# A change to a kernel

A Trainium2 kernel in raw Bass. Each change is traced through the code before it is run; then its result is given, and at the end why.

## The inputs

From the reference program:

~~~python
kernel_name = 'mk_xattn_ffn_d1_seqx_r4_7d3f17'
~~~

The reference program's inputs, by name, type and shape:

~~~text
x: float32 [2, 512, 1024]
ctx_4096: float32 [2, 1024, 1024]
L0_xattn_Wq: float32 [1024, 4096]
L0_xattn_Wk: float32 [1024, 1024]
L0_xattn_Wv: float32 [1024, 1024]
L0_xattn_Wo: float32 [4096, 1024]
L0_xattn_q_norm_w: float32 [128]
L0_xattn_k_norm_w: float32 [128]
L0_ffn_A: float32 [64, 16, 1024]
L0_ffn_B: float32 [64, 1024, 16]
L0_ffn_Wr: float32 [64, 1024]
~~~

## The kernel

This version passes the check below. Parts that the changes do not touch are left out, as marked.

~~~python
import concourse.bass as bass
from concourse import mybir
from contextlib import ExitStack
F32 = mybir.dt.float32
F32R = mybir.dt.float32r
F16 = mybir.dt.float16
ACT = mybir.ActivationFunctionType
ALU = mybir.AluOpType
AX = mybir.AxisListType
P = 128
NB = 2
SQ = 512
SC = 1024
SK = SC + SQ
D = 1024
DC = D // P
HEADS = 32
KVH = 8
DH = 128
GRP = HEADS // KVH
QT = SQ // P
KT = SK // P
CW = 512
HPC = CW // DH
# ... lines 25 to 29 left out
GATE_SCALE = 32.0 / RANK
def split_matmul(nc, out, w_hi, w_lo, x_hi, x_lo, start, stop):
    nc.tensor.matmul(out, w_hi, x_hi, start=start, stop=False)
# ... lines 33 to 39 stand in the diff
    PIECE = DC * CTX_PIECE
    WROWS = PIECE // CW
    WP = DC // WROWS
    CP = SC // CTX_PIECE
    CT = SC // P
    RU = 6
    LAG_E = 3
    LO_PARTS = 2
    SPECIAL = 3
    SCALE = 2.0 ** 12
    TINY = 1e-30
    with ExitStack() as ctx:
        def sb(name, shape, dt=F32):
            return ctx.enter_context(nc.sbuf_tensor(name, shape, dt))
        def sem(name):
            return sems.enter_context(nc.semaphore(name))
# ... lines 56 to 59 left out
        kvx_hi = sb("kvx_hi", [P, DC, SQ], F32R)
        kvx_lo = sb("kvx_lo", [P, DC, SQ], F32R)
        w_hi = sb("w_hi", [P, 2, DC, CW], F32R)
        w_lo = sb("w_lo", [P, 2, DC, CW], F32R)
# ... lines 64 to 71 stand in the diff
        ss = sb("ss", [P, 2, 3, HPC])
        wn = sb("wn", [P, DH])
        wst = sb("wst", [P, 3])
        eps = sb("eps_a", [P, 2])
        ps_u = ctx.enter_context(nc.psum_tensor("ps_u", [P, RU, CW], F32))
# ... lines 77 to 86 left out
        s_unit = sem("a_unit")
        s_sq = sem("a_sq")
        s_ssum = sem("a_ssum")
        s_sqrt = sem("a_sqrt")
        s_rs = sem("a_rs")
        s_kn = sem("a_kn")
# ... lines 93 to 99 stand in the diff
        s_lnv = sem("a_lnv")
        s_lnq = sem("a_lnq")
        s_lnr = sem("a_lnr")
# ... lines 103 to 107 left out
        UNITS = []
# ... lines 109 to 118 left out
        NU = len(UNITS)
# ... lines 120 to 122 left out
        COLUMN = [0] * NCHUNK
        for b, kind, c, t, ch in UNITS:
            COLUMN[ch] = {"k": c, "v": NKV + c, "q": 2 * NKV + c}[kind]
        NORMED = [u for u in range(NU) if UNITS[u][1] != "v"]
# ... lines 127 to 132 stand in the diff
        SPREAD_AT = {2: 0, 4: 1, 7: 2, 9: 3, B1 - 2: 4, B1: 5, B1 + 3: 6, B1 + 5: 7}
        ITEMS = [("w", 0, 0, -1), ("c", 0, 0, -1), ("w", 0, 1, -1), ("c", 0, 1, 0), ("c", 0, 2, 1), ("c", 0, 3, 3),
                 ("w", 1, 0, 5), ("w", 1, 1, 6)]
        CTX_WITH = [2 * NKV + 1 + 2 * p for p in range(CP)]
# ... lines 137 to 141 left out
        SPLIT_AT = {}
# ... lines 143 to 151 left out
        def split_target(i):
            kind, n, p, _ = ITEMS[i]
# ... lines 154 to 163 left out
        def wait_split(eng, i):
            if i < SPECIAL:
                eng.wait_ge(s_flo, 2 * (i + 1))
            else:
                eng.wait_ge(s_lo, LO_PARTS * (i + 1 - SPECIAL))
# ... lines 169 to 177 stand in the diff
                if kind == "w":
                    src = w_view[:, p * WROWS:(p + 1) * WROWS, COLUMN[n] * CW:(COLUMN[n] + 1) * CW]
                else:
                    src = ctx_t[n].rearrange("(j p) t -> p j t", p=P)[:, :, p * CTX_PIECE:(p + 1) * CTX_PIECE]
                if i >= 2:
                    wait_split(sp, i - 2)
                sp.dma_start(stage[:, i % 2, :].rearrange("p (j n) -> p j n", j=src.shape[1]),
                             src).then_inc(s_stage[i % 2], 16)
# ... lines 186 to 196 left out
            for s in range(1, NU + 1):
# ... lines 198 to 201 left out
                if s - 1 in NTH:
                    n = NTH[s - 1]
                    sp.wait_ge(s_l16, n + 1)
                    if n >= 3:
# ... lines 206 to 211 stand in the diff
                        sp.wait_ge(sem, count)
                    for sem, count in stored([u for u in OUT if u < B1]):
                        sp.wait_ge(sem, count)
                    loads.first(sp)
        def gpsimd(pool):
            nc.gpsimd.memset(eps[:, 0:1], RMS_EPS / (SCALE * SCALE)).then_inc(s_eps, 1)
            nc.gpsimd.memset(eps[:, 1:2], LN_EPS).then_inc(s_eps, 1)
            nc.gpsimd.memset(ident[:, :], 0.0).then_inc(s_id, 1)
# ... lines 220 to 228 left out
        def tensor(pe):
            pe.wait_ge(s_id, 2)
            def product(u):
                b, kind, c, t, ch = UNITS[u]
                hi, lo, cols = tokens(t)
# ... lines 234 to 240 left out
                last.then_inc(s_unit, 1)
            for u in range(NU):
                b, kind, c, t, ch = UNITS[u]
# ... lines 244 to 246 left out
                    if t >= CT:
                        pe.wait_ge(s_xlo, 2 * (QT * b + t - CT + 1))
                if u >= RU:
# ... lines 250 to 255 stand in the diff
                    tt = SPREAD_AT[u]
                    pe.wait_ge(s_xn, tt + 1)
                    for e in range(2):
# ... lines 259 to 265 left out
        def scalar(act):
            for i, w in enumerate((q_norm, k_norm)):
                act.dma_start(kn[:, 0, i * DH:(i + 1) * DH], w.partition_broadcast(P)).then_inc(s_w, 16)
            def split_hi(i):
                kind, n, p, _ = ITEMS[i]
                hi, lo = split_target(i)
                act.wait_ge(s_stage[i % 2], 16 * (i // 2 + 1))
                if kind == "w" and n >= 2:
                    act.wait_ge(s_unit, FINAL[n - 2] + 1)
                if kind == "c" and n:
                    act.wait_ge(s_unit, CTX_LEFT + 1)
                for rws in cut(hi, 2):
                    nc.scalar.activation(hi[:, rws, :], raw_of(i, hi)[:, rws, :], ACT.Copy).then_inc(s_hi, 1)
            for i in range(SPECIAL):
# ... lines 280 to 291 stand in the diff
                heads = slice(c * HPC, (c + 1) * HPC)
                act.wait_ge(s_turn[n % 3], turned(n))
                for h in range(2):
                    place = k_s[heads, b, h, :, t * P:(t + 1) * P] if kind == "k" else \
# ... lines 296 to 313 stand in the diff
                early = [i for i in SPLIT_AT.get(s, []) if i < 2 * SPECIAL]
                for i in early:
                    split_hi(i)
                if s in NTH:
                    n = NTH[s]
                    act.wait_ge(s_unit, s + 1)
                    if n >= 2:
                        act.wait_ge(s_l16, n - 1)
                    nc.scalar.activation(kn[:, n % 2, :], ps_u[:, s % RU, :], ACT.Square).then_inc(s_sq, 1)
                if s - 1 in NTH:
                    n = NTH[s - 1]
                    act.wait_ge(s_kn, n + 1)
# ... lines 326 to 333 stand in the diff
                    n = NTH[s]
                    act.wait_ge(s_ssum, n + 1)
                    nc.scalar.activation(ss[:, n % 2, 1, :], ss[:, n % 2, 0, :], ACT.Sqrt, bias=eps[:, 0:1],
                                         scale=1.0 / (DH * SCALE * SCALE)).then_inc(s_sqrt, 1)
# ... lines 338 to 346 stand in the diff
                        act.wait_ge(s_unit, B1 - 2 * QT + tt + 1)
                    for e in range(2):
                        act.wait_ge(s_xtr, 2 * tt + e + 1)
                        nc.scalar.activation(
                            kvx_hi[:, e * HPC:(e + 1) * HPC, tt % QT * P:(tt % QT + 1) * P],
                            ps_x[:, e, :].rearrange("p (j t) -> p j t", j=HPC), ACT.Copy).then_inc(s_xhi, 1)
# ... lines 353 to 357 left out
        def vector(dve):
            for i in range(SPECIAL):
                hi, lo = split_target(i)
# ... lines 361 to 383 left out
            def normed(u):
# ... lines 385 to 388 left out
                if UNITS[u][1] == "q":
                    for h in range(HPC):
                        cols = slice(h * DH, (h + 1) * DH)
                        last = nc.vector.scalar_tensor_tensor(kn[:, n % 2, cols], ps_u[:, u % RU, cols],
                                                              ss[:, n % 2, 2, h:h + 1], wn[:, :], ALU.mult, ALU.mult)
                    last.then_inc(s_kn, 1)
                    return
                nc.vector.tensor_tensor(kn[:, n % 2, :].rearrange("p (h d) -> p h d", h=HPC),
# ... lines 397 to 407 stand in the diff
                    dve.wait_ge(s_hi, 2 * i + h + 1)
                    nc.vector.tensor_tensor(lo[:, rws, :], raw_of(i, hi)[:, rws, :], hi[:, rws, :].bitcast(F32),
                                            ALU.subtract).then_inc(s_lo, 1)
            LINKS = 2
            for s in range(NU + LAG_E):
                if s - 1 in NORM_AT:
                    tt = NORM_AT[s - 1]
                    dve.wait_ge(s_lnq, tt + 1)
                    nc.vector.reciprocal(ln_r[:, tt % 2, 1:2], ln_r[:, tt % 2, 0:1]).then_inc(s_lnr, 1)
                    dve.wait_ge(s_lnr, tt + 1)
                    nc.vector.tensor_scalar(xt[:, tt % 2, :], xt[:, tt % 2, :], ln_mv[:, tt % 2, 0:1],
                                            ln_r[:, tt % 2, 1:2], ALU.subtract, ALU.mult).then_inc(s_xn, 1)
                early = [i for i in SPLIT_AT.get(s, []) if i < 2 * SPECIAL]
                for i in early:
                    split_lo(i)
                if s in NTH:
                    variance(s)
# ... lines 425 to 431 stand in the diff
                if s in SPREAD_AT:
                    tt = SPREAD_AT[s]
                    for e in range(2):
                        dve.wait_ge(s_xhi, 2 * tt + e + 1)
                        dst = slice(tt % QT * P, (tt % QT + 1) * P)
                        nc.vector.tensor_tensor(
                            kvx_lo[:, e * HPC:(e + 1) * HPC, dst],
                            ps_x[:, e, :].rearrange("p (j t) -> p j t", j=HPC),
                            kvx_hi[:, e * HPC:(e + 1) * HPC, dst].bitcast(F32), ALU.subtract).then_inc(s_xlo, 1)
# ... lines 441 to 448 left out
    banks = {u % RU: OUT[u] + 1 for u in range(NU - RU, NU)}
    return stored(range(NU)), banks, (sync, gpsimd, tensor, scalar, vector)
class TokenNorm:
    NE = D // CW
    def __init__(self, nc, ctx, acc, y, ident):
        def sem(name):
            return ctx.enter_context(nc.semaphore(name))
        self.nc, self.acc, self.ident = nc, acc, ident
        self.y_hi = y[:, 0:DC * SQ].rearrange("p (j t) -> p j t", j=DC)
        self.y_lo = y[:, DC * SQ:2 * DC * SQ].rearrange("p (j t) -> p j t", j=DC)
        self.st = ctx.enter_context(nc.sbuf_tensor("n_st", [P, self.NE, 6], F32))
        self.mv = ctx.enter_context(nc.sbuf_tensor("n_mv", [P, 2], F32))
        self.r = ctx.enter_context(nc.sbuf_tensor("n_r", [P, 2], F32))
        self.s_link = sem("n_link")
        self.s_var = sem("n_var")
        self.s_root = sem("n_root")
        self.s_yn = sem("n_yn")
        self.s_xtr = sem("n_xtr")
        self.s_xhi = sem("n_xhi")
        self.s_xlo = sem("n_xlo")
    def norm_vector(self, dve, t, yn):
        nc, st, mv, r = self.nc, self.st, self.mv, self.r
# ... lines 471 to 505 left out
    def spread_vector(self, dve, t, banks):
        n = t % QT
        for e in range(self.NE):
            dve.wait_ge(self.s_xhi, self.NE * t + e + 1)
            rows, cols = slice(e * HPC, (e + 1) * HPC), slice(n * P, (n + 1) * P)
# ... lines 511 to 521 stand in the diff
        def take(arena, n):
            cuts[0] += n
            return arena[:, cuts[0] - n:cuts[0]]
# ... lines 525 to 534 stand in the diff
        self.k_s, self.v_s, self.q_s = k_s, v_s, q_s
# ... lines 536 to 541 stand in the diff
    def key(self, eng, g, b, c):
        eng.dma_start(self.k16[:, :, self.key_place(b, c), :],
                      self.k_s[bass.ds(g, 1), b, :, :, c * CW:(c + 1) * CW].rearrange("o l d t -> d (o l) t"))\
# ... lines 545 to 553 stand in the diff
            .then_inc(self.s_q[n % 2], 16)
    def first(self, eng):
        for c in range(self.NC):
            self.key(eng, 0, 0, c)
        for n in range(2):
# ... lines 559 to 565 stand in the diff
    TOPS = BODY // NCH
    HALF = BODY // NB
    LAG_S = 12
    LAG_MAX = LAG_S + 1
    LAG_EXP = LAG_S + 3
    LAG_HI = LAG_S + 4
# ... lines 572 to 579 stand in the diff
    UNIT = HALF // N_WO
    PARTS = (3, 3, 2, 2, 2)
    PACKED = 5
    WHALF = D // 2
    WO_FROM = (GRP - 1) * KT + LAG_OLO + 2
    W_LEAD = 3
    SCALE = 2.0 ** 15
    V_CHUNK = loads.VT
    with ExitStack() as ctx:
        def sb(name, shape, dt=F32):
# ... lines 590 to 597 stand in the diff
        w_raw = sb("w_raw", [P, CW])[:, :]
        oraw = sb("oraw", [P, SQ])[:, :]
        pt16 = sb("pt16", [P, 2, 2 * KT, SQ], F16)
        mx = small[:, 0:2 * NCH].rearrange("p (r c) -> p r c", r=2)
# ... lines 602 to 608 left out
        ps_o = ctx.enter_context(nc.psum_tensor("ps_o", [P, SQ], F32))
        ps_m = ctx.enter_context(nc.psum_tensor("ps_m", [P, CW], F32))
        s_acc = sem("b_acc")
        s_carry = sem("b_carry")
# ... lines 613 to 620 left out
        s_rs = sem("b_rs")
        s_ri = sem("b_ri")
        s_hi = sem("b_hi")
# ... lines 624 to 631 stand in the diff
        s_olo = sem("b_olo")
        s_wo = sem("b_wo")
        s_add = sem("b_add")
# ... lines 635 to 637 left out
        def exists(k, y):
            return not (isinstance(k, int) and (k == 0 and y < 0 or k == KVH and y >= 0))
        def tiles(k, y):
            return k * BODY + (BODY + y + 1)
        def tops(k, t, each=1):
            return k * (each * TOPS) + each * (TOPS + t + 1)
        def turned(k, t):
            return k * (8 * TOPS) + (8 * TOPS + 16 * (t // 2 + 1))
        def heads(k, n):
            return k * HB + (HB + n + 1)
        def units(k, v):
# ... lines 649 to 658 left out
        for b in range(NB):
            for u in range(N_WO):
                for c in range(len(PARTS)):
                    raw = WO_FROM + b * HALF + u * UNIT + c
# ... lines 663 to 683 left out
        yn = pt16[:, 0, 0:8, :].rearrange("p t q -> p (t q)").bitcast(F32).rearrange("p (r d) -> p r d", r=2)
        def last_units(k):
            return isinstance(k, int) and k == KVH
        def alternate(k, b):
# ... lines 688 to 695 stand in the diff
        def w_piece(k, s, ahead=0):
            for raw, i in W_AT.items():
                if (raw - ahead) % BODY == s:
                    back = (raw - ahead) // BODY
# ... lines 700 to 702 left out
        def stores_done(eng):
            for sem, count in stores:
                eng.wait_ge(sem, count)
        def sync(sp):
            sp.sem_inc(s_wst, 32 * GRP)
            for r in range(2):
                sp.sem_inc(s_thi[r], 8 * TOPS)
# ... lines 710 to 716 stand in the diff
                sp.dma_start(pt16[:, n % 2, half * KT:(half + 1) * KT, i * P:(i + 1) * P],
                             p16[:, t % 2, half, :], transpose=True).then_inc(done[t % 2], 16)
            def fetch(k, s):
                first = isinstance(k, int) and k == 0
                n = s // KT
                if exists(k, s) and s % KT == 5 and not (first and n < 2):
                    sp.wait_ge(s_score, tiles(k, (n - 1) * KT - 1))
                    loads.query(sp, k, n)
                for b in range(NB):
# ... lines 726 to 728 left out
                    if s == start + 2:
                        sp.wait_ge(s_score, tiles(k, start - HALF - 1))
                        loads.key(sp, k, b, 0)
                    if s == start + LAG_S - 1:
                        for c in range(1, NCH):
# ... lines 734 to 742 stand in the diff
                    sp.wait_ge(s_wlo, splits(k, i - 1 - back * 2 * GRP))
                    sp.dma_start(w_raw, wo[bass.ds(k * (GRP * DH) + (h * DH - back * GRP * DH), DH),
                                            half * WHALF:(half + 1) * WHALF]).then_inc(s_wst, 16)
            def run(k):
                for s in slots(k):
# ... lines 748 to 752 left out
                    if t is not None:
                        turn(k, t, 1, s_lo, s_tlo)
            stores_done(sp)
            sp.dma_start(acc[:, :, :], x.rearrange("(t p) d -> p t d", p=P)).then_inc(s_acc, 16)
# ... lines 757 to 788 stand in the diff
                        pool.wait_ge(s_ohi, heads(k, n))
                        nc.gpsimd.tensor_tensor(o_lo[:, b, h, :], oraw, o_hi(b, h).bitcast(F32),
                                                ALU.subtract).then_inc(s_olo, 1)
                    if w_piece(k, s):
                        back, i = w_piece(k, s)
                        half, h = divmod(i, GRP)
                        cols = slice(half * WHALF, (half + 1) * WHALF)
                        pool.wait_ge(s_wst, k * (32 * GRP) + 32 * GRP * (1 - back) + 16 * (i + 1))
                        pool.wait_ge(s_wo, units(k, (N_WO + GRP - 1 if half == 0 else NB * N_WO - 1)
# ... lines 798 to 807 left out
        def tensor(pe):
# ... lines 809 to 811 left out
            def run(k):
                for s in slots(k):
                    y = s - LAG_S
                    if exists(k, y):
# ... lines 816 to 818 left out
                        b, r = n % HB // GRP, n % 2
                        if e == 0:
                            pe.wait_ge(loads.s_q[r], k * (8 * HB) + 16 * (n // 2 + 1))
                        if i == 0 and n % GRP == 0:
# ... lines 823 to 828 stand in the diff
                                     k16[:, 0, kc, :], k16[:, 1, kc, :], True, True).then_inc(s_score, 1)
                    if wo_part(k, s):
                        v, b, u, z0, z1 = wo_part(k, s)
                        if z0 == 0:
                            if u == 0:
                                pe.wait_ge(s_olo, heads(k, v // N_WO * GRP + GRP - 1))
                            if b == 0 and u % GRP == 0:
                                back = 0 if v >= 0 else 1
                                pe.wait_ge(s_wlo, splits(k, u + GRP - 1 - back * 2 * GRP))
# ... lines 838 to 849 left out
                    y = s - LAG_V
                    if exists(k, y):
# ... lines 852 to 865 stand in the diff
            for k in range(1, KVH + 1):
                run(k)
        def scalar(act):
            act.sem_inc(s_exp, TOPS)
            act.sem_inc(s_rs, TOPS)
            act.sem_inc(s_hi, 2 * TOPS)
            act.sem_inc(s_oraw, HB)
            act.sem_inc(s_ohi, HB)
            nc.scalar.activation(first_exp, ident[:, 0:1], ACT.Exp)
            nc.scalar.activation(exp_scale, score_scale, ACT.Copy, scale=-1.0).then_inc(s_esc, 1)
            act.wait_ge(s_esc, 1)
            def run(k):
                for s in slots(k):
                    n = at(k, s, LAG_O)
                    if n is not None:
# ... lines 881 to 887 stand in the diff
                        whole = ps_s[:, t % 2, :, :].rearrange("p c q -> p (c q)")
                        nc.scalar.activation(whole, whole, ACT.Exp, bias=nm[:, t % 2:t % 2 + 1],
                                             scale=exp_scale, accum_out=rs[:, t % 2, 0:1]).then_inc(s_exp, 1)
# ... lines 891 to 894 left out
                    if t is not None:
                        act.wait_ge(s_ri, tops(k, t))
                        act.wait_ge(s_thi[t % 2], turned(k, t - 2))
                        for part in (slice(0, 1), slice(1, NCH)):
                            nc.scalar.activation(p16[:, t % 2, 0, part.start * CW:part.stop * CW],
                                                 ps_s[:, t % 2, part, :].rearrange("p c q -> p (c q)"), ACT.Copy,
                                                 scale=ri[:, t % 2:t % 2 + 1]).then_inc(s_hi, 1)
                    n = at(k, s, LAG_O)
                    if n is not None:
                        b, h = n % HB // GRP, n % GRP
                        if h == 0:
# ... lines 906 to 919 stand in the diff
                        norm.spread_scalar(act, SPREAD_AT[s], ps_s[:, 0, 0:2, :])
            run(0)
            for k in range(1, KVH + 1):
                run(k)
        def vector(dve):
            dve.sem_inc(s_max, NCH * TOPS)
            dve.sem_inc(s_nm, TOPS)
            dve.sem_inc(s_ri, TOPS)
            dve.sem_inc(s_lo, 2 * TOPS)
            dve.sem_inc(s_add, NB * N_WO)
            def low(k, t, part):
                nc.vector.scalar_tensor_tensor(
                    p16[:, t % 2, 1, part.start * CW:part.stop * CW],
                    ps_s[:, t % 2, part, :].rearrange("p c q -> p (c q)"), ri[:, t % 2:t % 2 + 1],
                    p16[:, t % 2, 0, part.start * CW:part.stop * CW], ALU.mult, ALU.subtract).then_inc(s_lo, 1)
            def largest(k, t, i):
                dve.wait_ge(s_score, tiles(k, t * NCH + i))
                nc.vector.reduce_max(mx[:, t % 2, i:i + 1], ps_s[:, t % 2, chunks(t // QT, t % QT)[i], :], AX.X)\
# ... lines 938 to 943 stand in the diff
                    if t is not None:
                        dve.wait_ge(s_rs, tops(k, t))
                        nc.vector.reciprocal(ri[:, t % 2:t % 2 + 1], rs[:, t % 2, 1:2]).then_inc(s_ri, 1)
                    if ahead is not None:
                        largest(k, ahead, 1)
                    if t is not None:
                        dve.wait_ge(s_hi, tops(k, t, 2) - 1)
                        dve.wait_ge(s_tlo[t % 2], turned(k, t - 2))
# ... lines 952 to 960 left out
                    if ahead is not None:
                        largest(k, ahead, 2)
                        dve.wait_ge(s_max, tops(k, ahead, NCH))
                        dve.wait_ge(s_exp, tops(k, ahead - 2))
                        nc.vector.tensor_scalar(nmx[:, ahead % 2, :], mx[:, ahead % 2, :], score_scale, None, ALU.mult,
                                                ALU.min, accum_out=nm[:, ahead % 2:ahead % 2 + 1]).then_inc(s_nm, 1)
                    if t is not None:
                        dve.wait_ge(s_hi, tops(k, t, 2))
# ... lines 969 to 975 stand in the diff
                        norm.spread_vector(dve, SPREAD_AT[s], ps_s[:, 0, 0:2, :])
            run(0)
            for k in range(1, KVH + 1):
                run(k)
    return sync, gpsimd, tensor, scalar, vector
def experts(nc, a_t, b_r, acc, ident, stage, hgw, arena_b, norm, s_wr, out):
    TOP = 8
# ... lines 983 to 985 left out
    NE = D // CW
    NV = QT * NE
    with ExitStack() as ctx:
        def sb(name, shape, dt=F32):
            return ctx.enter_context(nc.sbuf_tensor(name, shape, dt))
        def sem(name):
            return ctx.enter_context(nc.semaphore(name))
# ... lines 993 to 1039 left out
        ITEMS = [(b, m) for b in range(NB) for m in range(MC)]
        STEPS = [("r", 0, 0), ("s", 0, 0)]
# ... lines 1042 to 1060 left out
        def _(pool):
            for i, (b, m) in enumerate(ITEMS):
                pool.wait_ge(s_stage[i % 2], 16 * (i // 2 + 1))
                raw = stage[:, i % 2, :]
                hi, lo = (half[:, m % 2, :, :].rearrange("p j n -> p (j n)") for half in (a_hi, a_lo))
# ... lines 1066 to 1170 left out
        def _(dve):
# ... lines 1172 to 1179 left out
            for kind, b, n in STEPS:
# ... lines 1181 to 1216 left out
                elif kind == "h":
                    if n > 0:
# ... lines 1219 to 1229 left out
                        if b == 0:
                            dve.wait_ge(s_bhi, m + 1)
                            nc.vector.tensor_tensor(b_lo[:, m, :], yn[:, m % 2, :],
                                                    b_hi[:, m, :].bitcast(F32), ALU.subtract).then_inc(s_blo, 1)
                elif kind == "y":
                    q = b * NV + n
                    dve.wait_ge(s_y, q + 1)
                    part = acc[:, b * QT + n // NE, n % NE * CW:(n % NE + 1) * CW]
                    nc.vector.tensor_tensor(part, part, ps_y[:, n % 2, :], ALU.add).then_inc(s_ot, 1)
def cross_attention_and_experts(nc, x, ctx_t, w_kvq, q_norm, k_norm, wo, a_t, b_r, wr_t, out):
# ... lines 1240 to 1252 stand in the diff
        stage = rows[:, 0:2 * D].rearrange("p (r d) -> p r d", r=2)
        p16 = rows[:, :].bitcast(F16).rearrange("p (r h t) -> p r h t", r=2, h=2)
# ... lines 1255 to 1269 stand in the diff
                def _(sp):
                    first[0](sp)
                    second[0](sp)
# ... lines 1273 to 1311 left out
~~~

## The check

Each version is built for the chip and then run in the instruction-level simulator with its race detector on. The run must end, and the outputs must be finite and agree with the reference within bounds. A version can fail by a data race, a semaphore race, a deadlock, NaN or inf, wrong values, a read of memory that it has not written, or a refusal by the build. The simulator fills memory that was never written with NaN and refuses most reads of bytes that still belong to an earlier tile.

## Change 1, to the kernel above

~~~diff
--- before.py
+++ after.py
@@ -33,7 +33,7 @@
     nc.tensor.matmul(out, w_hi, x_lo, start=False, stop=False)
     return nc.tensor.matmul(out, w_lo, x_hi, start=False, stop=stop)
 def projections(nc, sems, x, ctx_t, w_kvq, q_norm, k_norm, ident, rows, arena_a, arena_b, loads, s_st, k_s, v_s, q_s,
-                score_scale):
+                score_scale, spread):
     NKV = KVH // HPC
     NQC = HEADS // HPC
     CTX_PIECE = 256
@@ -64,8 +64,9 @@
         stage = sb("stage_a", [P, 2, PIECE])
         kn = sb("kn", [P, 2, CW])
         t16 = sb("t16", [P, 3, 2 * HPC, P], F16)
-        e_hi = sb("e_hi", [P, 2, CW], F32R)
-        e_lo = sb("e_lo", [P, 2, CW], F32R)
+        e_v = sb("e_v", [P, 2, CW])
+        vm = sb("vm", [P, NB * NKV * KT])
+        spread.all[0] = sb("vx_all0", [P, P])[:, :]
         ln_st = sb("ln_st_a", [P, 2, 2, 6])
         ln_mv = sb("ln_mv_a", [P, 2, 2])
         ln_r = sb("ln_r_a", [P, 2, 2])
@@ -93,7 +94,7 @@
         s_h16 = sem("a_h16")
         s_l16 = sem("a_l16")
         s_turn = [sem(f"a_turn{r}") for r in range(3)]
-        s_ehi = sem("a_ehi")
+        s_ehi = loads.s_ehi
         s_kq = [sem(f"a_kq{r}") for r in range(3)]
         s_elo = loads.s_elo
         s_dv = sem("a_dv")
@@ -127,6 +128,7 @@
         NTH = {u: n for n, u in enumerate(NORMED)}
         OUT = {u: n for n, u in enumerate(u for u in range(NU) if UNITS[u][1] == "v")}
         B1 = NU // NB
+        V0_END = max(u for u in OUT if u < B1)
         CTX_LEFT = max(u for u in range(B1) if UNITS[u][3] < CT)
         ARENA_LEFT = max(u for u in range(NU) if UNITS[u][3] < CT)
         NORM_AT = {0: 0, 2: 1, 5: 2, 7: 3, B1 - 6: 4, B1 - 4: 5, B1 + 1: 6, B1 + 3: 7}
@@ -169,9 +171,9 @@
         def turned(n):
             return 16 * (n // 3 + 1)
         def stored(units):
-            sems_of = [(s_kq, NTH), (s_st, OUT)]
-            return [(sem, 32 * sum(1 for u in units if u in order and order[u] % len(ring) == r))
-                    for ring, order in sems_of for r, sem in enumerate(ring) if any(u in order for u in units)]
+            sems_of = [(s_kq, NTH, 32), (s_st, OUT, 16)]
+            return [(sem, each * sum(1 for u in units if u in order and order[u] % len(ring) == r))
+                    for ring, order, each in sems_of for r, sem in enumerate(ring) if any(u in order for u in units)]
         def sync(sp):
             def load(i):
                 kind, n, p, _ = ITEMS[i]
@@ -206,6 +208,10 @@
                         sp.wait_ge(s_kq[n % 3], 32 * (n // 3))
                     sp.dma_start(t16[:, n % 3, :, :], n16[:, n % 2, :, :].rearrange("p h c -> p (h c)"),
                                  transpose=True).then_inc(s_turn[n % 3], 16)
+                if s == V0_END + 3:
+                    spread.to_dram(sp, 0)
+                if s == V0_END + 6:
+                    spread.from_dram(sp, 0)
                 if s == ARENA_LEFT + 1:
                     sp.wait_ge(s_unit, ARENA_LEFT + 1)
                     for sem, count in stored(NTH):
@@ -250,6 +256,7 @@
                     if u - RU in NTH:
                         pe.wait_ge(s_kn, NTH[u - RU] + 1)
                     else:
+                        pe.wait_ge(s_ehi, OUT[u - RU] + 1)
                         pe.wait_ge(s_elo, OUT[u - RU] + 1)
                 product(u)
                 if u in SPREAD_AT:
@@ -280,12 +287,16 @@
                 split_hi(i)
             def place_free(o):
                 if o >= 2:
-                    act.wait_ge(s_st[o % 2], 32 * (o // 2))
-            def out_hi(u):
+                    act.wait_ge(s_st[o % 2], 16 * (o // 2))
+            def out(u):
+                b, kind, c, t, ch = UNITS[u]
                 o = OUT[u]
                 place_free(o)
                 act.wait_ge(s_unit, u + 1)
-                nc.scalar.activation(e_hi[:, o % 2, :], ps_u[:, u % RU, :], ACT.Copy).then_inc(s_ehi, 1)
+                nc.scalar.activation(e_v[:, o % 2, :], ps_u[:, u % RU, :], ACT.Copy).then_inc(s_ehi, 1)
+                act.wait_ge(s_ehi, o + 1)
+                act.dma_start(v_s[c * HPC:(c + 1) * HPC, b, :, t, :].rearrange("h p d -> p h d"),
+                              e_v[:, o % 2, :].rearrange("p (h n) -> p h n", h=HPC)).then_inc(s_st[o % 2], 16)
             def store_turned(u):
                 b, kind, c, t, ch = UNITS[u]
                 n = NTH[u]
@@ -296,18 +307,6 @@
                         q_s[heads, b, h, :, (t - CT) * P:(t - CT + 1) * P]
                     act.dma_start(place.rearrange("h d t -> d h t"), t16[:, n % 3, h * HPC:(h + 1) * HPC, :])\
                         .then_inc(s_kq[n % 3], 16)
-            def store(u, lo):
-                b, kind, c, t, ch = UNITS[u]
-                o = OUT[u]
-                place = v_s[lo][c * HPC:(c + 1) * HPC, b, :, t, :].rearrange("h p d -> p h d")
-                if lo:
-                    act.wait_ge(s_elo, o + 1)
-                    src = e_lo
-                else:
-                    act.wait_ge(s_ehi, o + 1)
-                    src = e_hi
-                act.dma_start(place, src[:, o % 2, :].bitcast(F32).rearrange("p (h n) -> p h n", h=HPC))\
-                    .then_inc(s_st[o % 2], 16)
             act.wait_ge(s_eps, 2)
             act.wait_ge(s_wqs, 1)
             for s in range(NU + LAG_E + 1):
@@ -326,8 +325,6 @@
                     if n >= 2:
                         act.wait_ge(s_turn[(n - 2) % 3], turned(n - 2))
                     nc.scalar.activation(n16[:, n % 2, 0, :], kn[:, n % 2, :], ACT.Copy).then_inc(s_h16, 1)
-                if s - 1 in OUT:
-                    store(s - 1, 1)
                 if s - LAG_E in NTH:
                     store_turned(s - LAG_E)
                 if s in NTH:
@@ -338,9 +335,8 @@
                 for i in SPLIT_AT.get(s, []):
                     if i not in early:
                         split_hi(i)
-                if s < NU and s not in NTH:
-                    out_hi(s)
-                    store(s, 0)
+                if s in OUT:
+                    out(s)
                 if s in SPREAD_AT:
                     tt = SPREAD_AT[s]
                     if tt >= QT:
@@ -397,11 +393,16 @@
                                         ps_u[:, u % RU, :].rearrange("p (h d) -> p h d", h=HPC),
                                         ss[:, n % 2, 2, :].rearrange("p (h a) -> p h a", a=1).to_broadcast([P, HPC, DH]),
                                         ALU.mult).then_inc(s_kn, 1)
-            def out_lo(u):
+            def largest(u):
                 o = OUT[u]
-                dve.wait_ge(s_ehi, o + 1)
-                nc.vector.tensor_tensor(e_lo[:, o % 2, :], ps_u[:, u % RU, :], e_hi[:, o % 2, :].bitcast(F32),
-                                        ALU.subtract).then_inc(s_elo, 1)
+                dve.wait_ge(s_unit, u + 1)
+                nc.vector.tensor_reduce(vm[:, o:o + 1], ps_u[:, u % RU, :], AX.X, ALU.max, apply_absolute_value=True)\
+                    .then_inc(s_elo, 1)
+            def batch_largest(b):
+                n = NKV * KT
+                dve.wait_ge(s_elo, (b + 1) * n)
+                nc.vector.tensor_reduce(spread.vx[:, b:b + 1], vm[:, b * n:(b + 1) * n], AX.X, ALU.max)\
+                    .then_inc(spread.s_vx, 1)
             def split_lo(i):
                 hi, lo = split_target(i)
                 for h, rws in enumerate(cut(hi, 2)):
@@ -425,7 +426,13 @@
                 if s in NTH:
                     normed(s)
                 elif s < NU:
-                    out_lo(s)
+                    largest(s)
+                if s == V0_END:
+                    batch_largest(0)
+                if s == V0_END + 8:
+                    spread.scales(dve, 0)
+                if s == NU - 1:
+                    batch_largest(1)
                 for i in SPLIT_AT.get(s, []):
                     if i not in early:
                         split_lo(i)
@@ -511,11 +518,49 @@
             self.nc.vector.tensor_tensor(self.y_lo[:, rows, cols],
                                          banks[:, e, :].rearrange("p (j t) -> p j t", j=HPC),
                                          self.y_hi[:, rows, cols].bitcast(F32), ALU.subtract).then_inc(self.s_xlo, 1)
+class Spread:
+    TOP = 2.0 ** 14
+    TINY = 1e-30
+    STEPS = 5
+    def __init__(self, nc, ctx, out_scale):
+        def sem(name):
+            return ctx.enter_context(nc.semaphore(name))
+        self.nc, self.out_scale = nc, out_scale
+        self.v_x = nc.dram_tensor("v_x", (NB, P), F32, kind="Internal").ap()
+        self.vx = ctx.enter_context(nc.sbuf_tensor("vx", [P, NB], F32))
+        self.all = [None] * NB
+        self.st = ctx.enter_context(nc.sbuf_tensor("vx_st", [P, NB, 3], F32))
+        self.vr = ctx.enter_context(nc.sbuf_tensor("vr", [P, NB], F32))
+        self.vo = ctx.enter_context(nc.sbuf_tensor("vo", [P, NB], F32))
+        self.s_vx = sem("v_vx")
+        self.s_down = sem("v_down")
+        self.s_up = sem("v_up")
+        self.s_step = sem("v_step")
+    def to_dram(self, sp, b):
+        sp.wait_ge(self.s_vx, b + 1)
+        sp.dma_start(self.v_x[b].rearrange("(p o) -> p o", o=1), self.vx[:, b:b + 1]).then_inc(self.s_down, 16)
+    def from_dram(self, sp, b):
+        sp.wait_ge(self.s_down, 16 * (b + 1))
+        sp.dma_start(self.all[b], self.v_x[b].partition_broadcast(P)).then_inc(self.s_up, 16)
+    def scales(self, dve, b):
+        v, st, done = self.nc.vector, self.st, b * self.STEPS
+        dve.wait_ge(self.s_up, 16 * (b + 1))
+        v.tensor_reduce(st[:, b, 0:1], self.all[b], AX.X, ALU.max).then_inc(self.s_step, 1)
+        dve.wait_ge(self.s_step, done + 1)
+        v.tensor_scalar(st[:, b, 1:2], st[:, b, 0:1], self.TINY, None, ALU.max).then_inc(self.s_step, 1)
+        dve.wait_ge(self.s_step, done + 2)
+        v.reciprocal(st[:, b, 2:3], st[:, b, 1:2]).then_inc(self.s_step, 1)
+        v.tensor_scalar(self.vo[:, b:b + 1], st[:, b, 1:2], self.out_scale / self.TOP, None, ALU.mult)\
+            .then_inc(self.s_step, 1)
+        dve.wait_ge(self.s_step, done + 4)
+        v.tensor_scalar(self.vr[:, b:b + 1], st[:, b, 2:3], self.TOP, None, ALU.mult).then_inc(self.s_step, 1)
+    def ready(self, eng, b):
+        eng.wait_ge(self.s_step, (b + 1) * self.STEPS)
 class Loads:
     VT = 4
     NV = KT // VT
     NC = SK // CW
-    def __init__(self, nc, ctx, kq16, vp, arena_b, k_s, v_s, q_s):
+    def __init__(self, nc, ctx, kq16, v16, v_raw, arena_b, k_s, v_s, q_s):
         def sem(name):
             return ctx.enter_context(nc.semaphore(name))
         cuts = [0]
@@ -525,10 +570,8 @@
         nk = 2 * (self.NC + 1) * CW
         self.k16 = kq16[:, 0:nk].rearrange("p (l c t) -> p l c t", l=2, t=CW)
         self.q16 = kq16[:, nk:nk + 4 * SQ].rearrange("p (r l q) -> p r l q", r=2, l=2)
-        self.v_hi = take(vp, KT * DH).rearrange("p (t d) -> p t d", t=KT)
-        self.v_lo = take(vp, KT * DH).rearrange("p (t d) -> p t d", t=KT)
-        self.pt_hi = take(vp, 2 * SQ).rearrange("p (r q) -> p r q", r=2)
-        self.pt_lo = take(vp, 2 * SQ).rearrange("p (r q) -> p r q", r=2)
+        self.v16 = v16[:, :].rearrange("p (b l t d) -> p b l t d", b=NB, l=2, t=KT)
+        self.v_raw = v_raw[:, :].rearrange("p (t d) -> p t d", t=KT)
         cuts[0] = 0
         self.o_lo = take(arena_b, NB * GRP * SQ).rearrange("p (b h q) -> p b h q", b=NB, h=GRP)
         self.o_first = take(arena_b, 2 * SQ).rearrange("p (h q) -> p h q", h=2)
@@ -536,6 +579,7 @@
         self.s_k = [sem(f"l_k{c}") for c in range(self.NC)]
         self.s_v = [sem(f"l_v{m}") for m in range(self.NV)]
         self.s_q = [sem(f"l_q{r}") for r in range(2)]
+        self.s_ehi = sem("a_ehi")
         self.s_elo = sem("a_elo")
     def key_place(self, b, c):
         return b if c == 0 else c + 1
@@ -545,9 +589,9 @@
             .then_inc(self.s_k[c], 16)
     def value(self, eng, g, b, m):
         tiles = slice(m * self.VT, (m + 1) * self.VT)
-        for dst, src in zip((self.v_hi, self.v_lo), self.v_s):
-            eng.dma_start(dst[:, tiles, :].rearrange("p t d -> p (t d)").bitcast(F32),
-                          src[bass.ds(g, 1), b, :, tiles, :].rearrange("o p t d -> p (o t d)")).then_inc(self.s_v[m], 16)
+        eng.dma_start(self.v_raw[:, tiles, :].rearrange("p t d -> p (t d)"),
+                      self.v_s[bass.ds(g, 1), b, :, tiles, :].rearrange("o p t d -> p (o t d)"))\
+            .then_inc(self.s_v[m], 16)
     def query(self, eng, g, n):
         eng.dma_start(self.q16[:, n % 2, :, :],
                       self.q_s[bass.ds(g * GRP + n % GRP, 1), n // GRP, :, :, :].rearrange("o l d t -> d (o l) t"))\
@@ -559,7 +603,7 @@
             self.query(eng, 0, n)
         for m in range(self.NV):
             self.value(eng, 0, 0, m)
-def attention(nc, sems, stores, banks, small, score_scale, loads, wo, x, wr_t, acc, ident, p16, stage, hgw, norm, s_wr):
+def attention(nc, sems, stores, banks, small, score_scale, spread, loads, wo, x, wr_t, acc, ident, p16, stage, hgw, norm, s_wr):
     NCH = SK // CW
     HB = NB * GRP
     BODY = HB * KT
@@ -572,8 +616,9 @@
     LAG_LO = LAG_S + 4
     LAG_THI = LAG_S + 5
     LAG_TLO = LAG_S + 6
-    LAG_C = LAG_S + 18
-    LAG_V = LAG_S + 19
+    LAG_V = LAG_S + 18
+    LAG_CONV = LAG_V - KT
+    LAG_RAW = LAG_CONV - KT
     LAG_O = LAG_V + KT
     LAG_OLO = LAG_O + 1
     N_WO = QT * (D // CW)
@@ -590,8 +635,7 @@
             return ctx.enter_context(nc.sbuf_tensor(name, shape, dt))
         def sem(name):
             return sems.enter_context(nc.semaphore(name))
-        k16, q16, v_hi, v_lo = loads.k16, loads.q16, loads.v_hi, loads.v_lo
-        pt_hi, pt_lo, o_lo = loads.pt_hi, loads.pt_lo, loads.o_lo
+        k16, q16, v16, v_raw, o_lo = loads.k16, loads.q16, loads.v16, loads.v_raw, loads.o_lo
         wo_hi = sb("wo_hi", [P, GRP, D], F32R)
         wo_lo = sb("wo_lo", [P, GRP, D], F32R)
         o_rest = sb("o_rest", [P, NB * GRP - 2, SQ], F32R)
@@ -624,8 +668,9 @@
         s_lo = sem("b_lo")
         s_thi = [sem("b_thi0"), sem("b_thi1")]
         s_tlo = [sem("b_tlo0"), sem("b_tlo1")]
-        s_chi = sem("b_chi")
-        s_clo = sem("b_clo")
+        s_vsc = sem("b_vsc")
+        s_vhi = sem("b_vhi")
+        s_vlo = sem("b_vlo")
         s_pv = sem("b_pv")
         s_oraw = sem("b_oraw")
         s_ohi = sem("b_ohi")
@@ -688,8 +733,8 @@
             return last_units(k) and b == NB - 1
         def wo_bank(k, b, u):
             return ps_o[:, :] if alternate(k, b) and u % 2 else ps_m[:, :]
-        def shared(k, y):
-            return last_units(k) and y >= -KT
+        def values(k, b, m):
+            return (k * NB + b) * loads.NV + m + 1
         def slots(k):
             return range(LAST + 1 if last_units(k) else BODY)
         W_AT = {WO_FROM - 23 + UNIT * i: i for i in range(2 * GRP)}
@@ -710,7 +755,7 @@
                 sp.sem_inc(s_tlo[r], 8 * TOPS)
             def turn(k, t, half, ready, done):
                 n, i = t // QT, t % QT
-                sp.wait_ge((s_chi, s_clo)[half], tiles(k, (n - 2) * KT + KT - 1))
+                sp.wait_ge(s_pv, tiles(k, (n - 2) * KT + KT - 1))
                 sp.sem_inc(s_carry, 1)
                 sp.wait_ge(ready, tops(k, t, 2))
                 sp.sem_inc(s_carry, 1)
@@ -734,9 +779,13 @@
                             sp.wait_ge(s_score, tiles(k, start - NCH + c - 1))
                             loads.key(sp, k, b, c)
                     for m in range(loads.NV):
-                        if s == start + LAG_V - KT + (m + 1) * V_CHUNK + (0, 2, 1)[m]:
-                            sp.wait_ge(s_pv, tiles(k, start - KT + (m + 1) * V_CHUNK - 1))
+                        if s == start + LAG_RAW + m * V_CHUNK:
+                            sp.wait_ge(s_vlo, values(k, b, m) - loads.NV)
                             loads.value(sp, k, b, m)
+                if isinstance(k, int) and k == 0 and s == 2:
+                    spread.to_dram(sp, 1)
+                if isinstance(k, int) and k == 0 and s == 8:
+                    spread.from_dram(sp, 1)
                 if w_piece(k, s, W_LEAD):
                     back, i = w_piece(k, s, W_LEAD)
                     half, h = divmod(i, GRP)
@@ -757,32 +806,36 @@
             run(0)
             for k in range(1, KVH + 1):
                 run(k)
-            sp.wait_ge(s_clo, tiles(KVH, -1))
+            for t in (-2, -1):
+                sp.wait_ge(s_thi[t % 2], turned(KVH, t))
+                sp.wait_ge(s_tlo[t % 2], turned(KVH, t))
             sp.dma_start(hgw[:, 0, :].rearrange("p (j n) -> p j n", j=DC),
                          wr_t.rearrange("(j p) n -> p j n", p=P)).then_inc(s_wr, 16)
         def gpsimd(pool):
             pool.sem_inc(s_wlo, 2 * GRP)
             pool.sem_inc(s_whi, 2 * GRP)
-            pool.sem_inc(s_chi, BODY)
-            pool.sem_inc(s_clo, BODY)
             pool.sem_inc(s_olo, HB)
             stores_done(pool)
             def run(k):
                 for s in slots(k):
-                    y = s - LAG_C
-                    if exists(k, y):
-                        n, j = y // KT, y % KT
-                        if j == 0:
-                            for t in range(n * QT + QT - 2, n * QT + QT):
-                                pool.wait_ge(s_thi[t % 2], turned(k, t))
-                                pool.wait_ge(s_tlo[t % 2], turned(k, t))
-                        pool.wait_ge(s_pv, tiles(k, y - 2))
-                        pool.sem_inc(s_carry, 1)
-                        if not shared(k, y):
-                            nc.gpsimd.tensor_scalar(pt_hi[:, y % 2, :], pt16[:, n % 2, j, :], 1.0, 1.0,
-                                                    ALU.mult, ALU.mult).then_inc(s_chi, 1)
-                        nc.gpsimd.tensor_scalar(pt_lo[:, y % 2, :], pt16[:, n % 2, KT + j, :], 1.0, 1.0,
-                                                ALU.mult, ALU.mult).then_inc(s_clo, 1)
+                    for b in range(NB):
+                        m, rest = divmod(s - b * HALF - LAG_CONV, V_CHUNK)
+                        if rest or m not in range(loads.NV) or not exists(k, b * HALF):
+                            continue
+                        chunk = slice(m * V_CHUNK, (m + 1) * V_CHUNK)
+                        raw = v_raw[:, chunk, :].rearrange("p t d -> p (t d)")
+                        hi, lo = (v16[:, b, h, chunk, :].rearrange("p t d -> p (t d)") for h in range(2))
+                        if k == 0 and m == 0:
+                            spread.ready(pool, b)
+                        pool.wait_ge(loads.s_v[m], 16 * (k * NB + b + 1))
+                        if k > 0:
+                            pool.wait_ge(s_pv, tiles(k, (b + 1) * HALF - BODY - 1))
+                        nc.gpsimd.tensor_scalar(raw, raw, spread.vr[:, b:b + 1], 1.0, ALU.mult, ALU.mult)\
+                            .then_inc(s_vsc, 1)
+                        pool.wait_ge(s_vsc, values(k, b, m))
+                        nc.gpsimd.tensor_scalar(hi, raw, 1.0, 1.0, ALU.mult, ALU.mult).then_inc(s_vhi, 1)
+                        pool.wait_ge(s_vhi, values(k, b, m))
+                        nc.gpsimd.tensor_tensor(lo, raw, hi, ALU.subtract).then_inc(s_vlo, 1)
                     n = at(k, s, LAG_OLO)
                     if n is not None:
                         b, h = n % HB // GRP, n % GRP
@@ -823,6 +876,7 @@
                             pe.wait_ge(loads.s_k[c], k * (16 * NB) + 16 * (n // GRP + 1))
                         pe.wait_ge(s_lo, tops(k, t - 2, 2) - (1 if c == 0 else 0))
                         if isinstance(k, int) and k == 0 and t < 2:
+                            pe.wait_ge(loads.s_ehi, banks[t * NCH + c])
                             pe.wait_ge(loads.s_elo, banks[t * NCH + c])
                         kc, qs = loads.key_place(b, c), slice(i * P, (i + 1) * P)
                         split_matmul(nc, ps_s[:, t % 2, c, :], q16[:, r, 0, qs], q16[:, r, 1, qs],
@@ -852,14 +906,14 @@
                         n, j = y // KT, y % KT
                         b = n % HB // GRP
                         if n % GRP == 0 and j % V_CHUNK == 0:
-                            pe.wait_ge(loads.s_v[j // V_CHUNK], k * (32 * NB) + 32 * (n // GRP + 1))
+                            pe.wait_ge(s_vlo, values(k, b, j // V_CHUNK))
                         if j == 0:
                             pe.wait_ge(s_oraw, heads(k, n - 1))
-                        pe.wait_ge(s_clo, tiles(k, y))
-                        if shared(k, y):
-                            pe.wait_ge(s_chi, tiles(k, y))
-                        split_matmul(nc, ps_o[:, :], v_hi[:, j, :], v_lo[:, j, :],
-                                     pt_hi[:, y % 2, :], pt_lo[:, y % 2, :], j == 0, j == KT - 1).then_inc(s_pv, 1)
+                            for t in range(n * QT + QT - 2, n * QT + QT):
+                                pe.wait_ge(s_thi[t % 2], turned(k, t))
+                                pe.wait_ge(s_tlo[t % 2], turned(k, t))
+                        split_matmul(nc, ps_o[:, :], v16[:, b, 0, j, :], v16[:, b, 1, j, :], pt16[:, n % 2, j, :],
+                                     pt16[:, n % 2, KT + j, :], j == 0, j == KT - 1).then_inc(s_pv, 1)
                     if last_units(k) and s in SPREAD_AT:
                         norm.spread_tensor(pe, SPREAD_AT[s], yn, ps_s[:, 0, 0:2, :])
             run(0)
@@ -881,7 +935,9 @@
                         b, h = n % HB // GRP, n % GRP
                         act.wait_ge(s_pv, tiles(k, n * KT + KT - 1))
                         act.wait_ge(s_olo, heads(k, n - 1))
-                        nc.scalar.activation(oraw, ps_o[:, :], ACT.Copy, scale=1.0 / SCALE).then_inc(s_oraw, 1)
+                        if k == 0 and h == 0:
+                            spread.ready(act, b)
+                        nc.scalar.activation(oraw, ps_o[:, :], ACT.Copy, scale=spread.vo[:, b:b + 1]).then_inc(s_oraw, 1)
                     t = at(k, s, LAG_EXP, NCH)
                     if t is not None:
                         act.wait_ge(s_nm, tops(k, t))
@@ -906,14 +962,6 @@
                             act.wait_ge(s_wo, units(k, n // GRP * N_WO + N_WO - 1 - NB * N_WO))
                         act.wait_ge(s_oraw, heads(k, n))
                         nc.scalar.activation(o_hi(b, h), oraw, ACT.Copy).then_inc(s_ohi, 1)
-                    y = s - LAG_C
-                    if exists(k, y) and shared(k, y):
-                        n, j = y // KT, y % KT
-                        if j == 0:
-                            for t in range(n * QT + QT - 2, n * QT + QT):
-                                act.wait_ge(s_thi[t % 2], turned(k, t))
-                        act.wait_ge(s_pv, tiles(k, y - 2))
-                        nc.scalar.activation(pt_hi[:, y % 2, :], pt16[:, n % 2, j, :], ACT.Copy).then_inc(s_chi, 1)
                     if last_units(k) and s in NORM_AT:
                         norm.norm_scalar(act, NORM_AT[s])
                     if last_units(k) and s in SPREAD_AT:
@@ -938,6 +986,8 @@
                     .then_inc(s_max, 1)
             def run(k):
                 for s in slots(k):
+                    if k == 0 and s == 2 * KT + 4:
+                        spread.scales(dve, 1)
                     t, ahead = at(k, s, LAG_LO, NCH), at(k, s, LAG_MAX, NCH)
                     if ahead is not None:
                         largest(k, ahead, 0)
@@ -969,7 +1019,7 @@
                         low(k, t, slice(1, NCH))
                     if last_units(k) and s in NORM_AT:
                         if NORM_AT[s] == 0:
-                            dve.wait_ge(s_clo, tiles(k, -KT - 1))
+                            dve.wait_ge(s_pv, tiles(k, -KT - 1))
                             dve.wait_ge(s_add, units(k, -N_WO - 1))
                         norm.norm_vector(dve, NORM_AT[s], yn)
                     if last_units(k) and s in SPREAD_AT:
@@ -1240,13 +1290,15 @@
     x_rows = x.rearrange("b s d -> (b s) d")
     out_rows = out.rearrange("b s d -> (b s) d")
     k_s = nc.dram_tensor("k_s", (KVH, NB, 2, P, SK), F16, kind="Internal").ap()
-    v_s = [nc.dram_tensor(n, (KVH, NB, P, KT, DH), F32, kind="Internal").ap() for n in ("v_hi_s", "v_lo_s")]
+    v_s = nc.dram_tensor("v_s", (KVH, NB, P, KT, DH), F32, kind="Internal").ap()
     q_s = nc.dram_tensor("q_s", (HEADS, NB, 2, P, SQ), F16, kind="Internal").ap()
     with ExitStack() as outer:
         ident = outer.enter_context(nc.sbuf_tensor("ident", [P, P], F32))
         with ExitStack() as early:
             kq16 = early.enter_context(nc.sbuf_tensor("kq16", [P, 2 * (SK // CW + 1) * CW + 4 * SQ], F16))
-            vp = early.enter_context(nc.sbuf_tensor("vp", [P, 2 * KT * DH + 4 * SQ], F32R))
+            v16 = early.enter_context(nc.sbuf_tensor("v16", [P, NB * 2 * KT * DH], F16))
+            v_raw = early.enter_context(nc.sbuf_tensor("v_raw", [P, KT * DH], F32))
+            vx_all = early.enter_context(nc.sbuf_tensor("vx_all1", [P, P], F32))
         arena_a = outer.enter_context(nc.sbuf_tensor("arena_a", [P, DC * SC], F32R))
         arena_b = outer.enter_context(nc.sbuf_tensor("arena_b", [P, DC * SC], F32R))
         rows = outer.enter_context(nc.sbuf_tensor("rows", [P, 2 * SK], F32))
@@ -1255,15 +1307,18 @@
         small = outer.enter_context(nc.sbuf_tensor("small", [P, 24], F32))
         s_st = [outer.enter_context(nc.semaphore(n)) for n in ("a_st0", "a_st1")]
         score_scale = small[:, 15:16]
-        loads = Loads(nc, outer, kq16, vp, arena_b, k_s, v_s, q_s)
+        spread = Spread(nc, outer, 2.0 ** -15)
+        spread.all[1] = vx_all[:, :]
+        loads = Loads(nc, outer, kq16, v16, v_raw, arena_b, k_s, v_s, q_s)
         stores, banks, first = projections(nc, outer, x_rows, ctx_t, w_kvq, q_norm, k_norm, ident, rows, arena_a,
-                                           arena_b, loads, s_st, k_s, v_s, q_s, score_scale)
+                                           arena_b, loads, s_st, k_s, v_s, q_s, score_scale,
+                                           spread)
         with ExitStack() as ctx:
             acc = ctx.enter_context(nc.sbuf_tensor("acc", [P, NB * QT, D], F32))
             hgw = rows[:, 2 * D:3 * D].rearrange("p (r q) -> p r q", r=2)
             norm = TokenNorm(nc, ctx, acc, arena_a, ident)
             s_wr = ctx.enter_context(nc.semaphore("c_wr"))
-            second = attention(nc, outer, stores, banks, small, score_scale, loads, wo, x_rows, wr_t, acc, ident, p16,
+            second = attention(nc, outer, stores, banks, small, score_scale, spread, loads, wo, x_rows, wr_t, acc, ident, p16,
                                stage, hgw, norm, s_wr)
             with nc.Block() as block:
                 @block.sync
~~~

### Trace

1. Hunks, in order.
   - `projections` takes `spread`. `e_hi`/`e_lo` give way to `e_v`, `vm`, `vx_all0`; `s_ehi` moves to `loads`.
   - Value stores become one fp32 DMA: 16 per store on `s_st`.
   - Sync gains `to_dram(0)`/`from_dram(0)`. PE waits on `s_ehi` and `s_elo`.
   - Scalar: `out(u)`. Vector: `largest`, `batch_largest`, `scales(0)`.
   - Class `Spread`: DRAM `v_x`, small tiles, four semaphores.
   - `Loads`: `v16`, `v_raw` replace `v_hi`, `v_lo`, `pt_hi`, `pt_lo`.
   - Attention: lags, `values`, `turn`, value fetch, Pool conversion, PE operands, the `oraw` scale, removed `s_chi`/`s_clo`, `scales(1)`.
   - Top level: `v_s` becomes one tensor; early tensors are resized.

2. Early aliases. `kq16` takes 6144 x 2 = 12288 B, `v16` 12288, `v_raw` 6144, `vx_all1` 512: 31232 B. The old pair came to 12288 + 20480 = 32768 B, exactly `arena_a`. The new set fits inside it. `all[1]` lies there too, and is first written at attention slot 8, after sync's `ARENA_LEFT` wait. `all[0]` is its own tile because the arena is then in use.

3. Space in attention. ident 512, arenas 65536, rows 12288, acc 32768, `wo_hi`/`wo_lo` 32768, `o_rest` 12288, `w_raw` and `oraw` 4096, `pt16` 49152 give 209408 B. `small` and the norm tiles add 160, Spread 48: 209616 B against about 212992. Padding is not printed, but about 3.3 KB remains. Projections drops 8192 B and adds 4096 + 192 + 512.

4. Value stores. For o=0,1 there is no wait; o=2 waits `s_st[0]>=16`; o=47 waits `s_st[1]>=368`, after 23 odd stores. Each store is issued after `act.wait_ge(s_ehi, o + 1)`. Two stores of one parity are never in flight together, so full multiples of 16 mean landed data. `stored` uses 16 per V store and 32 per K/Q store, matching the increments.

5. Do both readers release a bank of `ps_u`? The reader on Scalar raises `s_ehi`, the reader on Vector `s_elo`; PE waits for both before reuse. Attention PE also waits for both through `banks`.
   Previously `out_lo` waited on `s_ehi`, putting the reads one after the other. Now `act.wait_ge(s_unit, u + 1)` and `dve.wait_ge(s_unit, u + 1)` release two reads of one bank together. The Trainium skill's PSUM page says such a read pair can raise `PSUM_COLLISION` on the chip. The bytes are not changed, so it is no ordinary read/write race; whether the simulator's detector reports read against read is not shown. This remains open as a risk.

6. Maximum of batch 0. The V units of one batch number 2 x 12 = 24. At `V0_END` the wait is `s_elo>=24`, and `vm[:, 0:24]` is complete. Batch 1 waits 48 at `NU - 1`; `banks` indexes `OUT` for the last six units, so `NU - 1` is a V unit. `s_vx` is 1, then 2. `to_dram` waits it, `from_dram` waits 16 or 32 on `s_down`, `scales` waits 16 or 32 on `s_up`. DRAM write before read is therefore ordered by full completion.

7. `scales`. For b=0 the steps give 1, 2, 3 (reciprocal), 4 (`vo`), a wait for 4, then 5 (`vr`). For b=1 they run from 6 to 10. Reciprocal and `vo` both read `st[...,1]`, after its wait; `vr` reads the reciprocal after 4, and Vector is FIFO. Is a reader able to run on four steps? `ready` asks for 5 or 10, so no.

8. Value lags: LAG_V=30, LAG_CONV=18, LAG_RAW=6. Conversion slots are 18, 22, 26 and 66, 70, 74; PV begins at 30 and 78. Fetches run at 6, 10, 14 and 54, 58, 62. At k=0,b=1,m=0 fetch waits `values-3`=1, the first conversion. At k=1,b=0 it waits 4, the conversion of (0,1,0). `loads.s_v` counts 16 per half. The skip for k=0,b=0, loaded by `first`, lies in left-out lines.

9. Pool conversion. In-place scale, wait `s_vsc`, hi, wait `s_vhi`, lo, `s_vlo`. All operands are SBUF, and each dependent read waits for its producer. Overwrite of `v16`: b=0 waits PV tile -49, the end of the previous body's batch 0; b=1 waits tile -1. Both are the last readers of that half. `k == 0` needs no wait. At k=8 `exists(8, b*48)` is false, so no conversion lacks a load.

10. Does `values(k, b, ...)` on PE mistake a negative head? With y=s-30, n starts at -3. The wait needs `n % GRP == 0`; n=-4 would ask for the next body, but is never reached. Heads 0 and 4 ask for 6k+m+1 and 6k+3+m+1, the right counts. Heads -3..-1 pick b=1, still held in `v16`.

11. `pt16` is now read by PE directly. At j=0 PE waits the last turn of each parity, hi and lo: earlier turns of that parity precede them by the p16 reuse waits. Reuse waits `s_pv` for head n-2's last tile; its matmul raises the semaphore, and PE completes matmuls in order. `yn` overlays `pt16[:, 0]`, last used by head -2, and the new `s_pv` wait at `-KT-1` is that head's end.

12. Cycle test. Sync turn of head n at slot 12n+17 waits PE's PV at slot 12n+17. PE's score there needs Vector's work of slot 12n+13, which needs older turns. PV of head n-2 needs turns finished at 12(n-2)+27. No edge points back. Pool's conversion at 66 needs loads of 54; `ready(1)` needs `scales` at 28, which needs sync slots 2 and 8. The `oraw` copy at 12n+42 follows the last PV at 12n+41.

13. End of attention. `hgw` covers part of p16's row r=1; sync waits the last turns of both parities. `y_lo` now covers `v16` of b=1, read until slot 29. The spread's slots are left out; PE transposes feed those writes, and the old layout had values in the same arena read until slot 31. The visible lags move PV earlier.

14. Numbers. V becomes v*2^14/max, within fp16. P carries 2^15. `vo` = max*2^-15/2^14 undoes both. TINY keeps the reciprocal finite. fp16 hi+lo keeps about 22 bits.

15. Weighing. Counts, reuse waits, aliases and scales close. The riskiest new access is the pair of unordered reads of one `ps_u` bank: its overwrite is closed by PE's two waits, `s_ehi` and `s_elo`, but read against read stays open and would be a PSUM bank conflict if checked. The printed dependencies favour a pass, with that as the main reservation.

Verdict before the run: it passes the check (chance of passing: 62 in 100).

### Result

The version failed with a data race.

~~~text
PsumBankConflict: PSUM bank conflict (core 0): Activation READ(ps_u) and the earlier DVE READ(ps_u) both use PSUM bank 0, partitions 0-31, and nothing orders them: the earlier instruction is DVE instruction #129 and engine Activation is only synchronized with DVE instructions through #126.
Prior Instruction I-20836 : DVE TensorReduce wait:S[a_unit]>=25 out=[dt.float32@vm_set:[[48, 128], [1, 1]]] in=[dt.float32@ps_u_set:[[3072, 128], [1, 512]]] op=AluOpType.max axis=AxisListType.X apply_absolute_value=True  update:S[a_elo]++1
Current Instruction I-16748 : ACT Activation wait:S[a_unit]>=25 out=[dt.float32@e_v_set:[[1024, 128], [1, 512]]] in=[dt.float32@ps_u_set:[[3072, 128], [1, 512]], 0, 1, 0] func=ActivationFunctionType.Copy  update:S[a_ehi]++1
~~~

## Trying a fix

Step 5 found this. In the message both instructions wait on a_unit>=25: unit 24, bank 24 % 6 = 0. Activation's Copy to e_v and Vector's TensorReduce to vm share it. largest lost the s_ehi wait that out_lo had; restoring it there orders every such pair.

~~~diff
--- before.py
+++ after.py
@@ -396,5 +396,5 @@
             def largest(u):
                 o = OUT[u]
-                dve.wait_ge(s_unit, u + 1)
+                dve.wait_ge(s_ehi, o + 1)
                 nc.vector.tensor_reduce(vm[:, o:o + 1], ps_u[:, u % RU, :], AX.X, ALU.max, apply_absolute_value=True)\
                     .then_inc(s_elo, 1)
~~~

out raises s_ehi once per V unit, after its own s_unit wait, so o + 1 proves both the matmul and the Scalar read finished. Scalar's copy never waits for largest of the same unit, so the wait adds no cycle beyond the one out_lo had. No space or count changes. The main risk is a second fault in the new Pool conversion, the spread DMAs or the overlaid tiles, which the first message could have hidden. Chance of passing: 80 in 100.

The patched version passed the check.

The pass confirms that ordering the two reads was enough; the patched version was not run on a chip. The patch cures the fault and keeps the new stores and the maximum. Scalar and Vector again read the bank of a V unit one after the other, as before the change. A wait on `s_elo` in `out`, before the copy, could stand instead, with `largest` waiting on `s_unit`; it was not run. Both waits together would deadlock, since each reader would wait for the other. With the patch as run, PE's added waits on `s_ehi` are implied by those on `s_elo`.

## Why change 1 failed

The deciding rule is in the Trainium skill's PSUM page: two engines may not touch one bank × quadrant at the same time, reads against reads included. The matmul's one increment of `s_unit` released both readers, and PE's waits protect only the later overwrite of the slot. Before the change, `dve.wait_ge(s_ehi, o + 1)` in `out_lo` put Vector's read after Scalar's.

A chip would meet the fault if the reads overlap: the page reports `PSUM_COLLISION` measured on such pairs, and says that colliding readers mostly get wrong data.

The trace in hindsight. Step 5 found the exact pair and cited the page, then left it open, which was fair on what was printed: "whether the simulator's detector reports read against read is not shown". Step 15 turned that into a pass, assuming without grounds that such a pair might be let through. Nothing printed orders the two reads, whatever the schedule.

"The bytes are not changed, so it is no ordinary read/write race" is true but beside the point, since the hazard belongs to the bank.

The byte totals of step 3 (209616 B, about 3,200 B left before padding), the store counts of step 4 and the value counts of step 8 recount correctly. Step 13 is off by one: with the old `LAG_V` of 31 the last value read, y = -1, was at slot 30, not 31. This has no bearing on the failure.

To carry over. When a change drops or moves a wait between two engines that access the same PSUM bank and quadrant, check that their accesses are still ordered with each other, even if both only read. A PE wait for both before overwriting does not do this.
